# A change to a kernel

A Trainium2 kernel in raw Bass. Each change is traced through the code before it is run; then its result is given, and at the end why.

## The inputs

From the reference program:

~~~python
kernel_name = 'mk_gnn_ffn_d1_gnn_r32_45f451'
~~~

The reference program's inputs, by name, type and shape:

~~~text
x: float32 [3125, 256]
src: int32 [50000]
dst: int32 [50000]
edge_weight: float32 [50000]
L0_gnn_W1: float32 [256, 256]
L0_gnn_b1: float32 [256]
L0_gnn_W2: float32 [256, 256]
L0_gnn_b2: float32 [256]
L0_gnn_eps: float32 [1]
L0_gnn_offset: float32 [256]
L0_gnn_scale: float32 [256]
L0_ffn_Wr: float32 [256, 8]
L0_ffn_br: float32 [8]
L0_ffn_ln_g: float32 [8, 256]
L0_ffn_ln_b: float32 [8, 256]
L0_ffn_W1: float32 [8, 256, 1024]
L0_ffn_b1: float32 [8, 1024]
L0_ffn_W2: float32 [8, 1024, 256]
L0_ffn_b2: float32 [8, 256]
~~~

## The kernel

This version passes the check below. Parts that the changes do not touch are left out, as marked.

~~~python
from contextlib import ExitStack
import numpy as np
import concourse.bass as bass
from concourse import mybir
ALU = mybir.AluOpType
ACT = mybir.ActivationFunctionType
AX_X = mybir.AxisListType.X
F32 = mybir.dt.float32
F16 = mybir.dt.float16
BF16 = mybir.dt.bfloat16
I32 = mybir.dt.int32
U32 = mybir.dt.uint32
P = 128
def moe_gnn_program(nc, x, src, dst, edge_weight, gW1, gb1, gW2, gb2, geps, goffset, gscale,
                    Wr, br, ln_g, ln_b, W1, b1, W2, b2, out):
    N, D = x.shape
    E = src.shape[0]
    NE, _, H = W1.shape
    KC, HC = D // P, H // P
    NT = (N + P - 1) // P
    LAST = N - (NT - 1) * P
    NB = NT
    U = 8
# ... lines 24 to 34 left out
    KTOP = 2
    LN_EPS, GNN_EPS = 1e-5, 1e-10
    RC = KTOP * NT
    FT = (N * KTOP + NE * (P - 1)) // P
    FT += -FT % 4
    WSCALE = 32.0
    WE = 2 * KC * H
    assert WE == 2 * HC * D
    PREP2 = (S1 // U - 1 - 2 * NE) // 2
# ... lines 44 to 51 stand in the diff
        def sem(name):
            return ctx.enter_context(nc.semaphore(name))
        bank = [ctx.enter_context(nc.psum_tensor(f"bank{i}", [P, 512], F32)) for i in range(8)]
        Wall = sb("Wall", [P, 2 * NE * WE], F16)
        RA = sb("RA", [P, NT * D], F32)
        RB = sb("RB", [P, NT * D], F32)
        gbuf = sb("gbuf", [P, U, D], F32)
        stage = sb("stage", [P, KC * H], F32)
        W2BASE = NE * WE
        def f32view(t, at, n):
            return t[:, 2 * at:2 * (at + n)].bitcast(F32)
        w2f = W2BASE // 2
        x_in = f32view(Wall, w2f, NT * D).rearrange("p (t d) -> p t d", d=D)
        xl = f32view(Wall, w2f + NT * D, NT * D).rearrange("p (t d) -> p t d", d=D)
        acc = RA[:, :].rearrange("p (t d) -> p t d", d=D)
        h2, xn = acc, acc
        x1 = RB[:, :].rearrange("p (t d) -> p t d", d=D)
# ... lines 69 to 77 left out
        at = EC * PAY
# ... lines 79 to 83 left out
        lo_wt = RB[:, at:at + SR * P].rearrange("p (s n) -> p s n", s=SR)
        at += SR * P
        lo_rest = RB[:, at:at + SR * P // 2].bitcast(BF16).rearrange("p (s n) -> p s n", s=SR)
        at += SR * P // 2
        hi16 = RB[:, at:at + SR * SMAX // 2].bitcast(F16).rearrange("p (s n) -> p s n", s=SR)
# ... lines 89 to 91 left out
        at = w2f + 2 * NT * D
        for c in range(2):
            rec_i.append(f32view(Wall, at, SLOTS[c]).bitcast(I32))
            at += SLOTS[c]
            rec_f.append(f32view(Wall, at, 2 * SLOTS[c]).rearrange("p (c k) -> p c k", k=2))
            at += 2 * SLOTS[c]
        assert w2f + PREP2 * WE // 2 <= w2f + 2 * NT * D
# ... lines 99 to 105 stand in the diff
        xs = [RA[:, q * D:(q + 1) * D] for q in range(XR)]
        at = XR * D
        xhi, xlo, hhi, hlo, h32, ysb = [], [], [], [], [], []
        for q in range(2):
            for lst, n in ((xhi, D // 2), (xlo, D // 2), (hhi, H // 2), (hlo, H // 2)):
                lst.append(RA[:, at:at + n].bitcast(F16))
                at += n
            h32.append(RA[:, at:at + H])
            at += H
            ysb.append(RA[:, at:at + D])
            at += D
        assert at <= NT * D
        aggT, h1T, xT = ([stage[:, (2 * k + q) * D:(2 * k + q + 1) * D] for q in range(2)] for k in range(3))
        ident = sb("ident", [P, P], F32)
        ones = sb("ones", [P, P], F32)
        above = sb("above", [P, P], F32)
        upto = sb("upto", [32, 32], F32)
        iota_i = RA[:, 0:256].bitcast(I32)
        iota_f = sb("iota_f", [P, P], F32)
        iota_h = sb("iota_h", [P, 256], F16)
        tile_at = sb("tile_at", [P, NT], F32)
        part_i = sb("part_i", [P, 1], F32)
        zero_h = sb("zero_h", [P, 256], F16)
        one_h = sb("one_h", [P, 1], F16)
        one_b = sb("one_b", [3, P], BF16)
        Sw = sb("Sw", [P, 4, P], F32)
        pay_slot = sb("pay_slot", [P, 2, HALF, PAY], F32)
        idx_slot = sb("idx_slot", [P, U], I32)
        rec_slot = sb("rec_slot", [P, 2, HALF, 2], F32)
        blk_tab = [sb(f"blk_tab{c}", [1, SLOTS[c] // HALF], I32) for c in range(2)]
# ... lines 136 to 143 stand in the diff
        lnt = sb("lnt", [P, 4, NT], F32)
        rstd = sb("rstd", [P, NT], F32)
        nmr = sb("nmr", [P, NT], F32)
        mean1 = sb("mean1", [P, NT], F32)
        ends = sb("ends", [P, 1], F32)
        small = Sw[:, :, :].rearrange("p s n -> p (s n)")
        stats = small[:, 0:NT * 6].rearrange("p (t s) -> p t s", s=6)
        at = NT * 6
        cnt, cprev, first = (small[:, at + 32 * k:at + 32 * (k + 1)] for k in range(3))
        at += 96
        room_i, room_f = small[:, at:at + 33].bitcast(I32), small[:, at + 34:at + 67]
        at += 68
# ... lines 156 to 162 stand in the diff
        e_src, e_dst, e_tmp = ei
        ew = gbuf[:, 0:2, :].rearrange("p a d -> p (a d)")[:, 0:EC]
        blk_h = gbuf[:, 2:4, :].rearrange("p a d -> p (a d)")[:, 0:EC // 2].bitcast(F16)
        pos_i = gbuf[:, 6:8, :].rearrange("p a d -> p (a d)")[:, 0:CMAX].bitcast(I32)
        pos_j = gbuf[:, 6:8, :].rearrange("p a d -> p (a d)")[:, CMAX:2 * CMAX].bitcast(I32)
        rt = gbuf[:, :, :].rearrange("p a d -> p (a d)")
        def rslice(k, n):
            return rt[:, 200 * k:200 * k + n]
        lg = rslice(0, NT * NE).rearrange("p (t e) -> p t e", e=NE)
        eq = rslice(1, NT * NE).rearrange("p (t e) -> p t e", e=NE)
        cand = rslice(2, NT * NE).rearrange("p (t e) -> p t e", e=NE)
        topv = rslice(3, 2 * NT).rearrange("p (k t) -> p k t", k=2)
        topi = rslice(4, 2 * NT).rearrange("p (k t) -> p k t", k=2)
        r_ok = rslice(5, NT)
        r_e = rslice(6, NT)
# ... lines 178 to 186 stand in the diff
        var_ready = sem("var_ready")
        root_done = sem("root_done")
        x1_done = sem("x1_done")
        hhi_done = sem("hhi_done")
# ... lines 191 to 193 left out
        dve_step = sem("dve_step")
        act_step = sem("act_step")
        pool_step = sem("pool_step")
        xl_scaled = sem("xl_scaled")
# ... lines 198 to 204 stand in the diff
        room_ready = sem("room_ready")
        past_ready = sem("past_ready")
        table_mm = sem("table_mm")
        bias_mm = sem("bias_mm")
# ... lines 209 to 225 left out
        w_done = sem("w_done")
        b1_mm = sem("b1_mm")
        b1_free = sem("b1_free")
        mlp_in = sem("mlp_in")
# ... lines 230 to 239 left out
        norm_out = sem("norm_out")
        r_mm = sem("r_mm")
        r_out = sem("r_out")
        lg_mm = sem("lg_mm")
# ... lines 244 to 253 stand in the diff
        fx_split = sem("fx_split")
        up_mm = sem("up_mm")
        gelu_done = sem("gelu_done")
# ... lines 257 to 268 stand in the diff
            rows = E // pcols
            rest = E - rows * pcols
            sp.wait_ge(const_done, 1)
            for a, t in ((src, e_src), (dst, e_dst), (edge_weight, ew)):
                sp.dma_start(t[0:rows, 0:pcols], a[0:rows * pcols].rearrange("(p c) -> p c", c=pcols)
                             ).then_inc(edges_in, 16)
                sp.dma_start(t[rows:rows + 1, 0:rest], a[rows * pcols:E].rearrange("(p c) -> p c", p=1)
                             ).then_inc(edges_in, 16)
            sp.wait_ge(const_done, 2)
            sp.dma_start(x_in[:, 0:NT - 1, :], x[0:FULL, :].rearrange("(t p) d -> p t d", p=P)).then_inc(x_loaded, 16)
            sp.dma_start(x_in[0:LAST, NT - 1, :], x[FULL:N, :]).then_inc(x_loaded, 16)
# ... lines 280 to 282 left out
            sp.dma_start(rows_in[80:96, :], ln_b.rearrange("e (c p) -> (e c) p", p=P)).then_inc(small_in, 16)
            sp.dma_start(rows_in[96:98, :], gb1.rearrange("(c p) -> c p", p=P)).then_inc(small_in, 16)
            sp.dma_start(eps1[:, :], geps.partition_broadcast(P)).then_inc(small_in, 16)
            sp.dma_start(Wr_sb[:, :, :], Wr.rearrange("(c p) e -> p c e", p=P)).then_inc(small_in, 16)
# ... lines 287 to 302 stand in the diff
            w2_v = W2.rearrange("e (c p) d -> p e c d", p=P)
            with sp.Fori(0, NE) as e:
                sp.wait_ge(b1_mm, 2 * e + 2)
                sp.wait_ge(w_done, 2 * e + 2)
                sp.dma_start(stage[:, :].rearrange("p (a c h) -> p a c h", a=1, c=KC),
                             w1_v[:, bass.ds(e, 1), :, :]).then_inc(staged, 16)
            sp.wait_ge(b1_mm, 2 * NE + 2)
            with sp.Fori(0, PREP2) as e:
                sp.wait_ge(w_done, 2 + 2 * NE + 2 * e)
                sp.dma_start(stage[:, :].rearrange("p (a c d) -> p a c d", a=1, c=HC),
                             w2_v[:, bass.ds(e, 1), :, :]).then_inc(staged, 16)
# ... lines 314 to 346 stand in the diff
            def link(ins):
                steps[0] += 1
                ins.then_inc(pool_step, 1)
                pool.wait_ge(pool_step, steps[0])
# ... lines 351 to 353 left out
            pool.nop().then_inc(const_done, 1)
            link(pool.memset(x_in[:, NT - 1, :], 0.0))
            pool.nop().then_inc(const_done, 1)
            link(pool.iota(iota_i[:, 0:1], [[1, 1]], base=0, channel_multiplier=1))
            link(pool.tensor_copy(part_i[:, :], iota_i[:, 0:1]))
            link(pool.iota(iota_i[:, :], [[1, 256]], base=0, channel_multiplier=0))
# ... lines 360 to 365 stand in the diff
            pool.memset(ones[:, :], 1.0)
            pool.memset(above[:, :], 1.0)
            pool.memset(upto[:, :], 1.0)
            pool.memset(rows_in, 0.0)
            link(pool.memset(ident[:, :], 0.0))
            pool.affine_select(out=ident[:, :], in_=ident[:, :], compare_op=ALU.not_equal, fill=1.0, base=0,
# ... lines 372 to 376 left out
            pool.nop().then_inc(const_done, 1)
            pool.wait_ge(xl_stored, 32)
            def gathers(tiles, before):
                with pool.Fori(0, tiles // U) as i:
                    for j in range(U):
# ... lines 382 to 384 left out
                        pool.sem_inc(slot_claimed, 1)
                        pool.indirect_dma_start(
                            out=gbuf[:, j, :], out_offset=None, in_=xl_d,
                            in_offset=bass.IndirectOffsetOnAxis(ap=idx_slot[:, j:j + 1].bitcast(U32), axis=0),
# ... lines 389 to 392 left out
            pool.wait_ge(mlp_in, 80)
            for g in range(NT // G):
                rows = x1[:, G * g:G * (g + 1), :]
                pool.tensor_tensor(rows, rows, gof_bc.rearrange("p (a d) -> p a d", a=1).to_broadcast([P, G, D]),
                                   ALU.add).then_inc(x_shift, 1)
            for t in range(NT):
                pool.wait_ge(xn_coef, t // G + 1)
# ... lines 400 to 427 stand in the diff
            pe.nop().then_inc(sort_mm, SR)
            pe.nop().then_inc(b1_mm, 2)
            pe.nop().then_inc(agg_mm, U)
            pe.nop().then_inc(ft_mm, 2)
            pe.nop().then_inc(up_mm, 4)
            pe.nop().then_inc(down_mm, 2)
            pe.wait_ge(const_done, 3)
            misc = bank[7]
            def prefixes(nth, B, S):
                pe.wait_ge(counts_ready, nth)
                mm(misc[:, 0:B], above[:, :], cnt[:, 0:B], start=True, stop=True)
                mm(misc[:, 32:32 + B], ones[:, :], cnt[:, 0:B], start=True, stop=True)
                mm(misc[0:B, 64:65], cnt[:, 0:B], ones[:, 0:1], start=True, stop=True).then_inc(counts_mm, 1)
                pe.wait_ge(room_ready, nth)
                mm(misc[0:B, 96:97], upto[0:B, 0:B], room_f[0:B, 32:33], start=True, stop=True).then_inc(ends_mm, 1)
                pe.wait_ge(past_ready, nth)
                mm(misc[0:1, 128:128 + S], one_h32[0:B, :], past[0:B, 0:S], start=True, stop=True).then_inc(table_mm, 1)
# ... lines 445 to 449 left out
            nc.tensor.transpose(misc[:, 0:P], rows_in, ident[:, :]).then_inc(bias_mm, 1)
# ... lines 451 to 461 left out
            def agg_step(g, gi, j):
# ... lines 463 to 465 left out
                mm(bank[5 + j % 2][:, 0:D], Sw[:, j % 4, :], gbuf[:, j, :], start=True, stop=True).then_inc(agg_mm, 1)
# ... lines 467 to 492 left out
            pe.wait_ge(mlp_in, 80)
            for n in range(-2, NT + 2 * G + 2):
# ... lines 495 to 502 left out
                if 0 <= t < NT:
                    pe.wait_ge(norm_out, t + 1)
                    if t >= 2:
                        pe.wait_ge(r_out, t - 1)
                    for kc in range(KC):
                        m = nc.tensor.transpose(bank[5 + t % 2][:, kc * P:kc * P + P], xn[:, t, kc * P:kc * P + P], ident[:, :])
                    m.then_inc(r_mm, 1)
                t = n + 1
                if 0 <= t < NT:
                    pe.wait_ge(t_out, t + 1)
                    if t >= 2:
                        pe.wait_ge(h1_out, KC * (t - 1))
                    for oc in range(KC):
                        for kc in range(KC):
                            m = mm(bank[2 + t % 2][:, oc * P:oc * P + P], gw1[:, kc, oc * P:oc * P + P],
                                   aggT[t % 2][:, kc * P:kc * P + P], start=kc == 0, stop=kc == KC - 1)
                    m.then_inc(h1_mm, 1)
                t = n
                if 0 <= t < NT:
# ... lines 522 to 528 stand in the diff
                    m.then_inc(h2_mm, 1)
                t = n - 2 * G - 2
                if 0 <= t < NT:
                    pe.wait_ge(r_out, t + 1)
                    for kc in range(KC):
                        m = mm(misc[:, t * NE:(t + 1) * NE], xT[t % 2][:, kc * P:kc * P + P], Wr_sb[:, kc, :],
# ... lines 535 to 540 stand in the diff
                for kc in range(KC):
                    m = nc.tensor.transpose(bank[6 + q % 2][:, kc * P:kc * P + P], xs[q][:, kc * P:kc * P + P], ident[:, :])
                m.then_inc(ft_mm, 1)
            def expert(t):
                return pe.value_load(exp_tab[0:1, bass.ds(t, 1)], min_val=0, max_val=NE - 1)
            def up(t, q, ex):
                e = pe.snap(ex * WE)
                pe.wait_ge(fx_split, 2 + t + 1)
                for hb in range(2):
                    pe.wait_ge(gelu_done, 2 * t + hb + 1)
                    for hc in range(HC // 2 * hb, HC // 2 * (hb + 1)):
                        o = bank[2 * q + hb][:, (hc % 4) * P:(hc % 4) * P + P]
                        for kc in range(KC):
                            w = [Wall[:, bass.ds(e + (part * KC + kc) * H + hc * P, P)] for part in range(2)]
                            xh, xo = xhi[q][:, kc * P:kc * P + P], xlo[q][:, kc * P:kc * P + P]
                            mm(o, w[0], xh, start=kc == 0, stop=False)
                            mm(o, w[0], xo, start=False, stop=False)
                            m = mm(o, w[1], xh, start=False, stop=kc == KC - 1)
                    m.then_inc(up_mm, 1)
            def down(t, q, ex):
                ew2 = pe.snap(ex * WE + W2BASE)
                eb = pe.snap(ex * D)
                pe.wait_ge(y_out, t + 1)
                mm(bank[4 + q][:, 0:D], one_b[:, :], b2rows[:, bass.ds(eb, D)], start=True, stop=False)
                pe.wait_ge(h_split, 2 + t + 1)
                for hc in range(HC):
                    w = [Wall[:, bass.ds(ew2 + part * HC * D + hc * D, D)] for part in range(2)]
                    hh, hl = hhi[q][:, hc * P:hc * P + P], hlo[q][:, hc * P:hc * P + P]
                    mm(bank[4 + q][:, 0:D], hh, w[0], start=False, stop=False)
                    mm(bank[4 + q][:, 0:D], hh, w[1], start=False, stop=False)
# ... lines 571 to 577 stand in the diff
            with pe.Fori(0, FT // XR - 1) as i:
                ex = [expert(XR * i + q) for q in range(XR + 1)]
                for q in range(XR):
                    turn(XR * i + q + 2, (q + 2) % XR, i + 1 + (q + 2) // XR)
                    up(XR * i + q + 1, (q + 1) % 2, ex[q + 1])
                    down(XR * i + q, q % 2, ex[q])
            ex = [expert(t) for t in range(FT - XR, FT)]
            for q in range(XR):
                t = FT - XR + q
                if t + 2 < FT:
                    turn(t + 2, (t + 2) % XR, (t + 2) // XR + 1)
                if t + 1 < FT:
# ... lines 590 to 592 left out
        def _(act):
            steps = [0]
            def link(ins):
                steps[0] += 1
                ins.then_inc(act_step, 1)
                act.wait_ge(act_step, steps[0])
            act.nop().then_inc(gelu_done, 4)
# ... lines 600 to 606 left out
            with act.Fori(0, NT) as t:
                act.activation(xl[:, bass.ds(t, 1), :], x_in[:, bass.ds(t, 1), :], ACT.Identity,
                               bias=nmr[:, bass.ds(t, 1)], scale=rstd[:, bass.ds(t, 1)]).then_inc(xl_done, 1)
# ... lines 610 to 613 left out
            act.activation(biasT[:, :], bank[7][:, 0:P], ACT.Copy).then_inc(bias_mm, 1)
            def pay(col, h):
                act.activation(pay_slot[:, h, :, :].rearrange("p c k -> p (c k)"),
                               epay.rearrange("p c k -> p (c k)")[:, bass.ds(col * PAY, HALF * PAY)], ACT.Copy).then_inc(pay_ready, 1)
            def idx(c, col, j):
                act.activation(idx_slot[:, j:j + 2], rec_i[c][:, bass.ds(col, 2)], ACT.Copy).then_inc(idx_ready, 1)
            def rec(c, col, h):
                act.activation(rec_slot[:, h, :, :].rearrange("p c k -> p (c k)"),
                               rec_f[c].rearrange("p c k -> p (c k)")[:, bass.ds(col * 2, HALF * 2)], ACT.Copy).then_inc(rec_ready, 1)
            def pay_next(col, h):
                act.wait_ge(sort_built, col + HALF)
                act.wait_ge(words_built, col + HALF)
# ... lines 626 to 633 left out
            def words(col, s, rest):
                h, jj = s // HALF, s % HALF
                act.wait_ge(hot_built, col + 1)
# ... lines 637 to 683 left out
            def w1_high(m):
                act.wait_ge(staged, 16 * (m // 2 + 1))
                act.activation(Wall[:, bass.ds((m // 2) * WE + (m % 2) * H, H)], stage[:, bass.ds((m % 2) * H, H)], ACT.Copy,
                               scale=biasT[:, bass.ds(64 + m, 1)]).then_inc(w_hi, 1)
            def w2_high(m):
                act.wait_ge(staged, 16 * (NE + m // 2 + 1))
                act.activation(Wall[:, bass.ds(W2BASE + (m // 2) * WE + (m % 2) * H, H)], stage[:, bass.ds((m % 2) * H, H)],
                               ACT.Copy, scale=WSCALE).then_inc(w_hi, 1)
# ... lines 692 to 704 left out
            act.wait_ge(w_done, 2 + 2 * (NE + PREP2))
            for n in range(-2, NT + 2 * G + 2):
                t = n + 2
                if 0 <= t < NT:
# ... lines 709 to 711 left out
                    act.activation(aggT[t % 2], bank[t % 2][:, 0:D], ACT.Copy).then_inc(t_out, 1)
                t = n - 2 * G - 2
                if 0 <= t < NT:
                    act.wait_ge(r_mm, t + 1)
                    if t >= 2:
                        act.wait_ge(lg_mm, t - 1)
                    act.activation(xT[t % 2], bank[5 + t % 2][:, 0:D], ACT.Copy).then_inc(r_out, 1)
# ... lines 719 to 730 left out
                if 0 <= t < NT:
                    act.wait_ge(h2_mm, t + 1)
                    act.activation(h2[:, t, :], bank[4][:, 0:D], ACT.Relu).then_inc(h2_relu, 1)
            act.wait_ge(var_ready, 3 + NT // G)
            act.activation(lnt[:, 1, :], lnt[:, 3, :], ACT.Sqrt).then_inc(root_done, 1)
            act.wait_ge(top_ready, 1)
            act.activation(gate[:, 1, :], r_e, ACT.Exp).then_inc(exp_done, 1)
            act.wait_ge(x1_done, NT)
            with act.Fori(2 * PREP2, 2 * NE) as m:
                w2_high(m)
            def x_high(t, q):
                act.wait_ge(ft_mm, 2 + t + 1)
                act.wait_ge(up_mm, 2 * t + 2)
                act.activation(xhi[q], bank[6 + q][:, 0:D], ACT.Copy).then_inc(fx_hi, 1)
# ... lines 745 to 756 left out
            with act.Fori(0, FT // 2 - 1) as i:
# ... lines 758 to 760 left out
            gelu(FT - 1, 1)
        @block.vector
        def _(dve):
            steps = [0]
            def link(ins):
                steps[0] += 1
                ins.then_inc(dve_step, 1)
                dve.wait_ge(dve_step, steps[0])
            dve.nop().then_inc(agg_added, 2)
            dve.nop().then_inc(b1_free, 1)
# ... lines 771 to 778 stand in the diff
            link(dve.tensor_scalar(e_tmp, e_src, 7, None, ALU.arith_shift_right))
            link(dve.tensor_copy(blk_h, e_tmp))
            link(dve.tensor_scalar(e_src, e_src, P - 1, None, ALU.bitwise_and))
            link(dve.tensor_scalar(e_tmp, e_dst, 1, None, ALU.arith_shift_right))
            link(dve.tensor_scalar(nwords[:, :, 1], e_tmp, 1.0, None, ALU.add))
            link(dve.tensor_scalar(e_dst, e_dst, 1, 7, ALU.bitwise_and, ALU.arith_shift_left))
# ... lines 785 to 787 left out
            link(dve.tensor_tensor(ew, ew, wwords[:, :, 1], ALU.subtract))
            link(dve.tensor_copy(wwords[:, :, 0], ew))
            link(dve.tensor_tensor(epay[:, :, 4], ew, wwords[:, :, 0], ALU.subtract))
            def place(nth, B, T, oh, cum, work, S, pos, table, misc=bank[7]):
# ... lines 792 to 797 left out
                dve.nop().then_inc(counts_ready, 1)
# ... lines 799 to 808 left out
                dve.nop().then_inc(room_ready, 1)
# ... lines 810 to 817 left out
                dve.nop().then_inc(past_ready, 1)
# ... lines 819 to 821 left out
            def edge_places(c):
# ... lines 823 to 840 left out
                dve.nop().then_inc(payload_set, 1)
# ... lines 842 to 849 left out
            def refine(r_, v_, tmp):
# ... lines 851 to 853 left out
                link(dve.scalar_tensor_tensor(out=r_, in0=tmp, scalar=1.5, in1=r_, op0=ALU.add, op1=ALU.mult))
            def coefficients(nth, lo, hi):
                dve.wait_ge(root_done, nth)
                refine(rstd[:, lo:hi], lnt[:, 2, lo:hi], lnt[:, 1, lo:hi])
                link(dve.scalar_tensor_tensor(out=nmr[:, lo:hi], in0=lnt[:, 0, lo:hi], scalar=-0.5, in1=rstd[:, lo:hi],
                                              op0=ALU.mult, op1=ALU.mult))
            edge_places(0)
            dve.wait_ge(x_loaded, 32)
            with dve.Fori(0, NT) as t:
                dve.bn_stats(stats[:, bass.ds(t, 1), :].rearrange("p a s -> p (a s)"),
                             x_in[:, bass.ds(t, 1), :].rearrange("p a d -> p (a d)")).then_inc(stats_done, 1)
            dve.wait_ge(stats_done, NT)
            moments(0, NT)
            link(dve.tensor_scalar(lnt[:, 2, :], lnt[:, 2, :], LN_EPS, None, ALU.add))
            dve.nop().then_inc(var_ready, 1)
# ... lines 869 to 874 stand in the diff
                dve.tensor_scalar(lo_hot[:, s, :], iota_h[:, 0:P], p_[0], None, ALU.is_equal).then_inc(hot_built, 1)
                if rest:
                    dve.tensor_scalar(lo_rest[:, s, :], iota_h[:, 0:P], p_[0], p_[4], ALU.is_equal, ALU.mult)
                dve.tensor_scalar(hi16[:, s, 0:S], iota_h[:, 0:S], p_[1], None, ALU.is_equal).then_inc(sort_built, 1)
            def records(c):
# ... lines 880 to 883 left out
                link(dve.tensor_scalar(odd, bank[1][:, 0:S], float(P), None, ALU.is_ge))
                link(dve.scalar_tensor_tensor(out=twice, in0=bank[0][:, 0:S], scalar=2.0, in1=odd, op0=ALU.mult, op1=ALU.add))
                link(dve.tensor_scalar(rec_i[c], twice, -2.0, 0.0, ALU.add, ALU.max))
                link(dve.scalar_tensor_tensor(out=rec_f[c][:, :, 0], in0=odd, scalar=-float(P), in1=bank[1][:, 0:S],
                                              op0=ALU.mult, op1=ALU.add))
# ... lines 889 to 893 left out
                dve.nop().then_inc(recs_taken, 1)
# ... lines 895 to 904 left out
            def sw_build(g, j):
                dve.wait_ge(agg_mm, g + 5)
                r = rec_slot[:, j // HALF, j % HALF, :]
                dve.tensor_scalar(Sw[:, j % 4, :], iota_f[:, 0:P], r[:, 0:1], r[:, 1:2], ALU.is_equal, ALU.mult).then_inc(sw_built, 1)
# ... lines 909 to 911 left out
            def agg_add(g, b, j):
# ... lines 913 to 915 left out
                dve.tensor_tensor(a, a, bank[5 + j % 2][:, 0:D], ALU.add).then_inc(agg_added, 1)
# ... lines 917 to 939 left out
            def w1_low(m):
                dve.wait_ge(w_hi, m + 1)
                at = (m // 2) * WE + (m % 2) * H
                dve.scalar_tensor_tensor(out=Wall[:, bass.ds(at + KC * H, H)],
                                         in0=stage[:, bass.ds((m % 2) * H, H)], scalar=biasT[:, bass.ds(64 + m, 1)],
                                         in1=Wall[:, bass.ds(at, H)], op0=ALU.mult, op1=ALU.subtract).then_inc(w_done, 1)
                dve.wait_ge(b1_mm, 2 + m + 1)
                dve.tensor_tensor(b1T[:, bass.ds(m * (HC // 2), HC // 2)], biasT[:, bass.ds(m * (HC // 2), HC // 2)],
                                  bank[7][:, 0:HC // 2], ALU.add).then_inc(b1_free, 1)
            def w2_low(m):
                dve.wait_ge(w_hi, 2 * NE + m + 1)
                at = W2BASE + (m // 2) * WE + (m % 2) * H
                dve.scalar_tensor_tensor(out=Wall[:, bass.ds(at + 2 * H, H)], in0=stage[:, bass.ds((m % 2) * H, H)],
                                         scalar=WSCALE, in1=Wall[:, bass.ds(at, H)],
                                         op0=ALU.mult, op1=ALU.subtract).then_inc(w_done, 1)
            dve.wait_ge(bias_mm, 2)
            link(dve.tensor_scalar(biasT[:, 64:80], biasT[:, 64:80], WSCALE, None, ALU.mult))
            dve.nop().then_inc(g_scaled, 1)
# ... lines 958 to 968 left out
            dve.wait_ge(mlp_in, 80)
            nstat = NT
            def row_stats(rows, t):
                dve.bn_stats(stats[:, t, :], rows[:, t, :]).then_inc(stats_done, 1)
            for n in range(NT + G + 1):
                u = n - G
                if n > 0 and n % G == 0:
                    g = n // G - 1
                    coefficients(2 + g, G * max(g - 1, 0), min(G * (g + 1), NT))
                    if g:
                        dve.nop().then_inc(xn_coef, 1)
                if 0 <= u < NT:
                    dve.scalar_tensor_tensor(out=h2[:, u, :], in0=h2[:, u, :], scalar=mean1[:, u:u + 1], in1=gsc_bc,
                                             op0=ALU.subtract, op1=ALU.mult).then_inc(centred, 1)
                if 0 <= u < NT:
                    dve.wait_ge(centred, u + 1)
                    dve.wait_ge(x_shift, u // G + 1)
                    dve.scalar_tensor_tensor(out=x1[:, u, :], in0=h2[:, u, :], scalar=rstd[:, u:u + 1], in1=x1[:, u, :],
                                             op0=ALU.mult, op1=ALU.add).then_inc(x1_done, 1)
                    dve.wait_ge(x1_done, u + 1)
# ... lines 989 to 994 left out
                if n % G == G - 1:
# ... lines 996 to 1009 left out
                    dve.nop().then_inc(var_ready, 1)
            dve.nop().then_inc(var_ready, 1)
            dve.wait_ge(root_done, 3 + NT // G)
            refine(lnt[:, 1, :], lnt[:, 3, :], lnt[:, 2, :])
            link(dve.tensor_tensor(lnt[:, 1, :], lnt[:, 1, :], lnt[:, 3, :], ALU.mult))
            dve.wait_ge(lg_mm, NT)
# ... lines 1016 to 1018 left out
            link(dve.tensor_tensor(lg, bank[7][:, 0:NT * NE].rearrange("p (t e) -> p t e", e=NE), bc_e(lnt[:, 1, :]), ALU.mult))
            link(dve.tensor_tensor(lg, lg, br_bc[:, :].rearrange("p (a e) -> p a e", a=1).to_broadcast([P, NT, NE]), ALU.add))
            link(dve.tensor_scalar(r_ok, tile_at[:, 0:NT], part_i[:, 0:1], float(N), ALU.add, ALU.is_lt))
            for k in range(KTOP):
                link(dve.tensor_reduce(topv[:, k, :], lg, AX_X, ALU.max))
                link(dve.tensor_tensor(eq, lg, bc_e(topv[:, k, :]), ALU.is_lt))
                link(dve.scalar_tensor_tensor(out=cand, in0=eq, scalar=float(NE), in1=e_row, op0=ALU.mult, op1=ALU.add))
                link(dve.tensor_reduce(topi[:, k, :], cand, AX_X, ALU.min))
                link(dve.tensor_tensor(eq, e_row, bc_e(topi[:, k, :]), ALU.is_equal))
                if k == 0:
                    link(dve.scalar_tensor_tensor(out=lg, in0=eq, scalar=-3.0e38, in1=lg, op0=ALU.mult, op1=ALU.add))
                link(dve.tensor_tensor(oh[:, :, k * NT:(k + 1) * NT].rearrange("p b t -> p t b"), eq, bc_e(r_ok), ALU.mult))
            link(dve.tensor_tensor(r_e, topv[:, 1, :], topv[:, 0, :], ALU.subtract))
# ... lines 1032 to 1064 stand in the diff
                dve.tensor_tensor(xlo[q], bank[6 + q][:, 0:D], xhi[q], ALU.subtract).then_inc(fx_split, 1)
            def h_parts(t, q):
                dve.wait_ge(gelu_done, 4 + 2 * t + 2)
                dve.wait_ge(down_mm, t + 1)
                dve.tensor_copy(hhi[q], h32[q]).then_inc(hhi_done, 1)
                dve.wait_ge(hhi_done, t + 1)
# ... lines 1071 to 1078 stand in the diff
            with dve.Fori(0, FT // 2 - 1) as i:
                for q in range(2):
                    x_low(2 * i + q + 2, q)
                    h_parts(2 * i + q + 1, 1 - q)
                    y_rows(2 * i + q, q, i)
# ... lines 1084 to 1098 stand in the diff
    from concourse.bass_utils import run_bass_kernel_spmd as _run
    nc = _bacc.Bacc("TRN2", target_bir_lowering=False, num_devices=1,
                    dynamic_dma_scratch_size=20480)
    arrays, args = {}, []
    for name, a in inputs.items():
        a = np.ascontiguousarray(a)
        arrays[f"in_{name}"] = a
        args.append(nc.dram_tensor(f"in_{name}", a.shape, mybir.dt.from_np(a.dtype), kind="ExternalInput").ap())
    out = nc.dram_tensor("out_dram", _OUT[0], F32, kind="ExternalOutput").ap()
# ... lines 1108 to 1110 left out
~~~

## The check

Each version is built for the chip and then run in the instruction-level simulator with its race detector on. The run must end, and the outputs must be finite and agree with the reference within bounds. A version can fail by a data race, a semaphore race, a deadlock, NaN or inf, wrong values, a read of memory that it has not written, or a refusal by the build. The simulator fills memory that was never written with NaN and refuses most reads of bytes that still belong to an earlier tile.

## Change 1, to the kernel above

~~~diff
--- before.py
+++ after.py
@@ -44,8 +44,9 @@
     G = 5
     assert NT % G == 0 and 0 < PREP2 < NE
     xl_d = nc.dram_tensor("xl_d", (N, D), F32, kind="Internal").ap()
-    xs_d = nc.dram_tensor("xs_d", (FT * P, D), F32, kind="Internal").ap()
-    ys_d = nc.dram_tensor("ys_d", (FT * P, D), F32, kind="Internal").ap()
+    xn_d = nc.dram_tensor("xn_d", (N + P, D), F32, kind="Internal").ap()
+    sum_d = nc.dram_tensor("sum_d", (N + P, D), F32, kind="Internal").ap()
+    biasrow_d = nc.dram_tensor("biasrow_d", (3, (NE + 1) * D), BF16, kind="Internal").ap()
     with ExitStack() as ctx:
         def sb(name, shape, dt):
             return ctx.enter_context(nc.sbuf_tensor(name, shape, dt))
@@ -99,7 +100,7 @@
         gw1 = f32view(Wall, at, KC * D).rearrange("p (c n) -> p c n", c=KC)
         gw2 = f32view(Wall, at + KC * D, KC * D).rearrange("p (c n) -> p c n", c=KC)
         at += 2 * KC * D
-        gb2_row = f32view(Wall, at, D)[0:1, :]
+        gb2_rows = f32view(Wall, at, D // 2).bitcast(BF16)[0:3, :]
         gsc_bc, gof_bc = (f32view(Wall, at + k * D, D) for k in range(1, 3))
         assert at + 3 * D <= NE * WE
         XR = 4
@@ -136,8 +137,13 @@
         exp_tab = sb("exp_tab", [1, FT], I32)
         biasT = sb("biasT", [P, P], F32)
         b1T = sb("b1T", [P, NE * HC], F32)
-        b2raw = gbuf[0:3, :, :].rearrange("p a d -> p (a d)")
+        BC = (NE + 1) * D // P
+        b2raw = sb("b2raw", [P, BC], F32)
+        b2parts = sb("b2parts", [P, 3, BC], BF16)
         b2rows = stage[0:3, 0:NE * D // 2].bitcast(BF16)
+        spare = sb("spare", [P, 1], F32)
+        slot_tok = sb("slot_tok", [P, FT], I32)
+        slot_gate = sb("slot_gate", [P, FT], F32)
         eps1 = sb("eps1", [P, 1], F32)
         Wr_sb = sb("Wr_sb", [P, KC, NE], F32)
         br_bc = sb("br_bc", [P, NE], F32)
@@ -156,7 +162,6 @@
         past = small[0:32, at:at + P].bitcast(F16)
         blk_row = stage[0:1, 1600:1600 + SMAX]
         assert at + P <= 4 * P
-        pos_u = sb("pos_u", [P, RC], I32)
         gate = sb("gate", [P, 2, NT], F32)
         rows_in = stage[:, 0:P]
         ei = [stage[:, (k + 1) * 400:(k + 1) * 400 + EC].bitcast(I32) for k in range(3)]
@@ -178,9 +183,13 @@
         r_oh = rt[:, 1400:1400 + NE * RC // 2].bitcast(F16)
         r_cum = rt[:, 1600:1600 + NE * RC // 2].bitcast(F16)
         r_tmp = rt[:, 800 + 50:800 + 50 + NT]
-        r_pos = stage[:, 512:512 + NE * RC]
-        pos_f = stage[:, 1024:1024 + RC]
-        bwork = stage[0:3, NE * D // 2:NE * D]
+        r_pos = rt[:, 0:NE * RC]
+        pos_f = rslice(2, RC)
+        pos_hi, pos_lo, node_no = (rt[:, 450 + 50 * k:450 + 50 * k + RC] for k in range(3))
+        pos_n = rslice(3, RC).bitcast(I32)
+        slot_lo = RB[:, :].rearrange("p (c n) -> p c n", n=P)
+        slot_hi = RA[:, 0:RC * 2 * FT].rearrange("p (c k n) -> p c k n", k=2, n=FT)
+        SCH = RC // 5
         edges_in = sem("edges_in")
         x_loaded = sem("x_loaded")
         stats_done = sem("stats_done")
@@ -198,7 +207,7 @@
         xl_done = sem("xl_done")
         acc_set = sem("acc_set")
         xl_stored = sem("xl_stored")
-        xs_zeroed = sem("xs_zeroed")
+        spare_zeroed = sem("spare_zeroed")
         counts_ready = sem("counts_ready")
         counts_mm = sem("counts_mm")
         ends_mm = sem("ends_mm")
@@ -244,10 +253,13 @@
         top_ready = sem("top_ready")
         exp_done = sem("exp_done")
         pos_ready = sem("pos_ready")
-        router_done = sem("router_done")
+        rows_stored = sem("rows_stored")
+        slot_lo_built = sem("slot_lo_built")
+        slot_hi_built = sem("slot_hi_built")
+        slots_mm = sem("slots_mm")
+        slots_ready = sem("slots_ready")
         b2_in = sem("b2_in")
         b2_ready = sem("b2_ready")
-        scattered = sem("scattered")
         xs_in = [sem(f"xs_in{q}") for q in range(XR)]
         ft_mm = sem("ft_mm")
         fx_hi = sem("fx_hi")
@@ -257,12 +269,11 @@
         h_split = sem("h_split")
         down_mm = sem("down_mm")
         y_out = sem("y_out")
-        y_stored = [sem(f"y_stored{q}") for q in range(2)]
-        combined_in = [sem(f"combined_in{j}") for j in range(U)]
-        combined = sem("combined")
+        y_added = [sem(f"y_added{q}") for q in range(2)]
         out_done = sem("out_done")
         block = ctx.enter_context(nc.Block())
         FULL = (NT - 1) * P
+        STORES = 16 * 2 * (NT // G + 1)
         @block.sync
         def _(sp):
             pcols = EC_FULL
@@ -287,16 +298,22 @@
             sp.dma_start(br_bc[:, :], br.partition_broadcast(P)).then_inc(small_in, 16)
             sp.dma_start(gw1, gW1.rearrange("(c p) n -> p c n", p=P)).then_inc(mlp_in, 16)
             sp.dma_start(gw2, gW2.rearrange("(c p) n -> p c n", p=P)).then_inc(mlp_in, 16)
-            sp.dma_start(gb2_row, gb2.rearrange("(a d) -> a d", a=1)).then_inc(mlp_in, 16)
+            sp.dma_start(b2raw[:, 0:BC - KC], b2.rearrange("e d -> (e d)").rearrange("(p c) -> p c", p=P)).then_inc(b2_in, 16)
+            sp.dma_start(b2raw[:, BC - KC:BC], gb2.rearrange("(p c) -> p c", p=P)).then_inc(b2_in, 16)
             sp.dma_start(gsc_bc, gscale.partition_broadcast(P)).then_inc(mlp_in, 16)
             sp.dma_start(gof_bc, goffset.partition_broadcast(P)).then_inc(mlp_in, 16)
             sp.wait_ge(xl_done, NT)
             sp.dma_start(xl_d[0:FULL, :].rearrange("(t p) d -> p t d", p=P), xl[:, 0:NT - 1, :]).then_inc(xl_stored, 16)
             sp.dma_start(xl_d[FULL:N, :], xl[0:LAST, NT - 1, :]).then_inc(xl_stored, 16)
             zrow = zero_h[:, :].bitcast(F32)
-            for h in range(2):
-                sp.dma_start(xs_d[:, h * P:(h + 1) * P].rearrange("(t p) d -> p t d", p=P),
-                             zrow.rearrange("p (a d) -> p a d", a=1).to_broadcast([P, FT, P])).then_inc(xs_zeroed, 16)
+            for rows in (xn_d, sum_d):
+                for h in range(KC):
+                    sp.dma_start(rows[N:N + P, h * P:(h + 1) * P], zrow).then_inc(spare_zeroed, 16)
+            sp.wait_ge(b2_ready, 1)
+            sp.dma_start(biasrow_d[:, 0:NE * D].rearrange("k (p c) -> p k c", p=P), b2parts[:, :, 0:BC - KC]).then_inc(b2_in, 16)
+            sp.dma_start(biasrow_d[:, NE * D:].rearrange("k (p c) -> p k c", p=P), b2parts[:, :, BC - KC:BC]).then_inc(b2_in, 16)
+            sp.wait_ge(b2_in, 64)
+            sp.dma_start(gb2_rows, biasrow_d[:, NE * D:]).then_inc(mlp_in, 16)
             sp.wait_ge(recs_taken, 1)
             sp.wait_ge(bias_mm, 2)
             w1_v = W1.rearrange("e (c p) h -> p e c h", p=P)
@@ -314,33 +331,27 @@
             sp.wait_ge(recs_taken, 2)
             sp.dma_start(x1[:, 0:NT - 1, :], x[0:FULL, :].rearrange("(t p) d -> p t d", p=P)).then_inc(x_again, 16)
             sp.dma_start(x1[0:LAST, NT - 1, :], x[FULL:N, :]).then_inc(x_again, 16)
-            sp.wait_ge(router_done, 1)
-            sp.dma_start(b2raw, b2.rearrange("e d -> (e d)").partition_broadcast(3)).then_inc(b2_in, 16)
+            for g in range(NT // G):
+                for rows, dst_d, ready in ((x1, sum_d, x1_done), (xn, xn_d, norm_out)):
+                    sp.wait_ge(ready, G * (g + 1))
+                    last = g == NT // G - 1
+                    full = G - 1 if last else G
+                    at = g * G * P
+                    sp.dma_start(dst_d[at:at + full * P, :].rearrange("(t p) d -> p t d", p=P),
+                                 rows[:, G * g:G * g + full, :]).then_inc(rows_stored, 16)
+                    if last:
+                        sp.dma_start(dst_d[FULL:N, :], rows[0:LAST, NT - 1, :]).then_inc(rows_stored, 16)
+            sp.wait_ge(lg_mm, NT)
             with sp.Fori(0, NE - PREP2) as e:
                 sp.wait_ge(w_done, 2 + 2 * NE + 2 * PREP2 + 2 * e)
                 sp.dma_start(stage[:, :].rearrange("p (a c d) -> p a c d", a=1, c=HC),
                              w2_v[:, bass.ds(e + PREP2, 1), :, :]).then_inc(staged, 16)
-            xs_v = xs_d.rearrange("(t p) d -> t p d", p=P)
-            ys_v = ys_d.rearrange("(t p) d -> t p d", p=P)
-            sp.wait_ge(scattered, 16 * RC)
-            for q in range(XR):
-                sp.dma_start(xs[q], xs_v[q]).then_inc(xs_in[q], 16)
-            with sp.Fori(0, FT // XR - 1) as i:
-                for q in range(XR):
-                    sp.wait_ge(ft_mm, 2 + XR * i + q + 1)
-                    sp.dma_start(xs[q], xs_v[bass.ds(XR * i + q + XR, 1), :, :].rearrange("a p d -> p (a d)")
-                                 ).then_inc(xs_in[q], 16)
-                    sp.wait_ge(y_out, 2 + XR * i + q + 1)
-                    sp.dma_start(ys_v[bass.ds(XR * i + q, 1), :, :].rearrange("a p d -> p (a d)"), ysb[q % 2]
-                                 ).then_inc(y_stored[q % 2], 16)
-            for q in range(XR):
-                sp.wait_ge(y_out, 2 + FT - XR + q + 1)
-                sp.dma_start(ys_v[FT - XR + q], ysb[q % 2]).then_inc(y_stored[q % 2], 16)
-            for t in range(NT):
-                n = P if t < NT - 1 else LAST
-                sp.wait_ge(combined, 2 * (t + 1))
-                sp.dma_start(out[t * P:t * P + n, :], x1[0:n, t, :]).then_inc(out_done, 16)
-            sp.wait_ge(out_done, 16 * NT)
+            sp.wait_ge(w_done, 2 + 4 * NE)
+            sp.dma_start(b2rows, biasrow_d[:, 0:NE * D]).then_inc(b2_in, 16)
+            for q in range(2):
+                sp.wait_ge(y_added[q], 16 * (FT // 2 + 1))
+            sp.dma_start(out, sum_d[0:N, :]).then_inc(out_done, 16)
+            sp.wait_ge(out_done, 16)
         @block.gpsimd
         def _(pool):
             steps = [0]
@@ -360,6 +371,7 @@
             pool.tensor_copy(iota_f[:, :], iota_i[:, 0:P])
             pool.tensor_copy(iota_h[:, :], iota_i[:, :])
             pool.tensor_scalar(tile_at[:, :], iota_i[:, 0:NT], float(P), None, ALU.mult)
+            pool.tensor_scalar(spare[:, :], part_i[:, :], float(N + 1), None, ALU.add)
             pool.memset(zero_h[:, :], 0.0)
             pool.memset(one_h[:, :], 1.0)
             pool.memset(one_b[:, :], 1.0)
@@ -400,28 +412,31 @@
                 pool.tensor_scalar(xn[:, t, :], x1[:, t, :], rstd[:, t:t + 1], nmr[:, t:t + 1],
                                    ALU.mult, ALU.add).then_inc(norm_out, 1)
             pool.wait_ge(pos_ready, 1)
-            pool.wait_ge(norm_out, NT)
-            pool.wait_ge(xs_zeroed, 32)
-            for k in range(KTOP):
-                for t in range(NT):
-                    n = P if t < NT - 1 else LAST
-                    pool.indirect_dma_start(
-                        out=xs_d, out_offset=bass.IndirectOffsetOnAxis(
-                            ap=pos_u[0:n, k * NT + t:k * NT + t + 1].bitcast(U32), axis=0),
-                        in_=xn[0:n, t, :], in_offset=None).then_inc(scattered, 16)
-            pool.wait_ge(y_stored[0], 16 * (FT // 2 + 1))
-            pool.wait_ge(y_stored[1], 16 * (FT // 2 + 1))
-            for t in range(NT):
-                n = P if t < NT - 1 else LAST
-                for k in range(KTOP):
-                    g = KTOP * t + k
-                    if g >= U:
-                        pool.wait_ge(combined, g - U + 1)
-                    pool.indirect_dma_start(
-                        out=gbuf[0:n, g % U, :], out_offset=None, in_=ys_d,
-                        in_offset=bass.IndirectOffsetOnAxis(
-                            ap=pos_u[0:n, k * NT + t:k * NT + t + 1].bitcast(U32), axis=0),
-                    ).then_inc(combined_in[g % U], 16)
+            pool.wait_ge(rows_stored, STORES)
+            for c in range(RC // SCH):
+                col = slice(c * SCH, (c + 1) * SCH)
+                pool.tensor_tensor(slot_lo[:, col, :],
+                                   iota_f[:, :].rearrange("p (a n) -> p a n", a=1).to_broadcast([P, SCH, P]),
+                                   pos_lo[:, col].rearrange("p (c a) -> p c a", a=1).to_broadcast([P, SCH, P]),
+                                   ALU.is_equal).then_inc(slot_lo_built, 1)
+            pool.wait_ge(slots_ready, 1)
+            pool.wait_ge(spare_zeroed, 64)
+            def node_rows(t):
+                return bass.IndirectOffsetOnAxis(ap=slot_tok[:, t:t + 1].bitcast(U32), axis=0)
+            def gather(t):
+                pool.indirect_dma_start(out=xs[t % XR], out_offset=None, in_=xn_d, in_offset=node_rows(t)
+                                        ).then_inc(xs_in[t % XR], 16)
+            for t in range(XR):
+                gather(t)
+            for t in range(FT):
+                if t + XR < FT:
+                    pool.wait_ge(ft_mm, 2 + t + 1)
+                    gather(t + XR)
+                pool.wait_ge(y_out, 2 + t + 1)
+                if t:
+                    pool.wait_ge(y_added[(t - 1) % 2], 16 * ((t - 1) // 2 + 2))
+                pool.indirect_dma_start(out=sum_d, out_offset=node_rows(t), in_=ysb[t % 2], in_offset=None,
+                                        compute_op=ALU.add).then_inc(y_added[t % 2], 16)
         @block.tensor
         def _(pe):
             mm = nc.tensor.matmul
@@ -522,7 +537,7 @@
                     pe.wait_ge(h1_out, KC * (t + 1))
                     if t >= 1:
                         pe.wait_ge(h2_relu, t)
-                    mm(bank[4][:, 0:D], ones[0:1, :], gb2_row, start=True, stop=False)
+                    mm(bank[4][:, 0:D], one_b[:, :], gb2_rows, start=True, stop=False)
                     for kc in range(KC):
                         m = mm(bank[4][:, 0:D], h1T[t % 2][:, kc * P:kc * P + P], gw2[:, kc, :],
                                start=False, stop=kc == KC - 1)
@@ -535,6 +550,13 @@
                                start=kc == 0, stop=kc == KC - 1)
                     m.then_inc(lg_mm, 1)
             prefixes(3, NE, FT)
+            for c in range(RC):
+                if c % SCH == 0:
+                    pe.wait_ge(slot_lo_built, c // SCH + 1)
+                    pe.wait_ge(slot_hi_built, c // SCH + 1)
+                m = mm(bank[0][:, 0:2 * FT], slot_lo[:, c, :], slot_hi[:, c, :, :].rearrange("p k n -> p (k n)"),
+                       start=c == 0, stop=c == RC - 1)
+            m.then_inc(slots_mm, 1)
             def turn(t, q, n):
                 pe.wait_ge(xs_in[q], 16 * n)
                 pe.wait_ge(fx_split, t + 1)
@@ -571,7 +593,7 @@
                     m = mm(bank[4 + q][:, 0:D], hl, w[0], start=False, stop=hc == HC - 1)
                 m.then_inc(down_mm, 1)
             pe.wait_ge(w_done, 2 + 4 * NE)
-            pe.wait_ge(b2_ready, 1)
+            pe.wait_ge(b2_in, 80)
             turn(0, 0, 1)
             turn(1, 1, 1)
             up(0, 0, expert(0))
@@ -771,8 +793,8 @@
             dve.nop().then_inc(fx_split, 2)
             dve.nop().then_inc(h_split, 2)
             dve.nop().then_inc(y_out, 2)
-            dve.nop().then_inc(y_stored[0], 16)
-            dve.nop().then_inc(y_stored[1], 16)
+            dve.nop().then_inc(y_added[0], 16)
+            dve.nop().then_inc(y_added[1], 16)
             dve.nop().then_inc(w_done, 2)
             dve.wait_ge(const_done, 3)
             dve.wait_ge(edges_in, 96)
@@ -869,6 +891,13 @@
             coefficients(1, 0, NT)
             dve.nop().then_inc(xl_scaled, 1)
             edge_places(1)
+            dve.wait_ge(b2_in, 32)
+            link(dve.tensor_scalar(b2raw[:, 0:BC - KC], b2raw[:, 0:BC - KC], WSCALE, None, ALU.mult))
+            for k in range(3):
+                link(dve.tensor_copy(b2parts[:, k, :], b2raw[:, :]))
+                if k < 2:
+                    link(dve.tensor_tensor(b2raw[:, :], b2raw[:, :], b2parts[:, k, :], ALU.subtract))
+            dve.nop().then_inc(b2_ready, 1)
             def sort_build(c, h, jj, s, S, rest):
                 dve.wait_ge(sort_mm, c + 1)
                 p_ = [pay_slot[:, h, jj, k:k + 1] for k in range(PAY)]
@@ -1032,33 +1061,39 @@
             dve.nop().then_inc(top_ready, 1)
             place(3, NE, RC, oh, r_cum.rearrange("p (b t) -> p b t", b=NE), r_pos.rearrange("p (b t) -> p b t", b=NE),
                   FT, pos_f, exp_tab[:, :])
-            link(dve.tensor_copy(pos_u[:, :], pos_f))
+            link(dve.tensor_copy(pos_n, pos_f))
+            link(dve.tensor_scalar(pos_n, pos_n, P - 1, None, ALU.bitwise_and))
+            link(dve.tensor_copy(pos_lo, pos_n))
             dve.nop().then_inc(pos_ready, 1)
+            link(dve.tensor_tensor(pos_hi, pos_f, pos_lo, ALU.subtract))
+            link(dve.tensor_scalar(pos_hi, pos_hi, 1.0 / P, None, ALU.mult))
             dve.wait_ge(exp_done, 1)
             link(dve.tensor_scalar(gate[:, 0, :], gate[:, 1, :], 1.0, None, ALU.add))
             link(dve.reciprocal(gate[:, 0, :], gate[:, 0, :]))
             link(dve.tensor_tensor(gate[:, 1, :], gate[:, 1, :], gate[:, 0, :], ALU.mult))
-            dve.nop().then_inc(router_done, 1)
+            link(dve.tensor_scalar(r_e, tile_at[:, 0:NT], part_i[:, 0:1], 1.0, ALU.add, ALU.add))
+            for k in range(KTOP):
+                link(dve.tensor_tensor(node_no[:, k * NT:(k + 1) * NT], r_e, r_ok, ALU.mult))
+                link(dve.tensor_tensor(gate[:, k, :], gate[:, k, :], r_ok, ALU.mult))
+            dve.wait_ge(rows_stored, STORES)
+            gates = gate[:, :, :].rearrange("p k t -> p (k t)")
+            for c in range(RC // SCH):
+                col = slice(c * SCH, (c + 1) * SCH)
+                per = lambda a: a[:, col].rearrange("p (c a) -> p c a", a=1).to_broadcast([P, SCH, FT])
+                node_hot, gate_hot = slot_hi[:, col, 0, :], slot_hi[:, col, 1, :]
+                link(dve.tensor_tensor(node_hot, iota_f[:, 0:FT].rearrange("p (a n) -> p a n", a=1).to_broadcast([P, SCH, FT]),
+                                       per(pos_hi), ALU.is_equal))
+                link(dve.tensor_tensor(gate_hot, node_hot, per(gates), ALU.mult))
+                link(dve.tensor_tensor(node_hot, node_hot, per(node_no), ALU.mult))
+                dve.nop().then_inc(slot_hi_built, 1)
             with dve.Fori(2 * PREP2, 2 * NE) as m:
                 w2_low(m)
-            dve.wait_ge(b2_in, 16)
-            dve.wait_ge(w_done, 2 + 4 * NE)
-            half = NE * D // 2
-            for a in range(2):
-                raw, parts = b2raw[:, a * half:(a + 1) * half], b2rows[:, a * half:(a + 1) * half]
-                link(dve.tensor_scalar(raw, raw, WSCALE, None, ALU.mult))
-                link(dve.tensor_copy(parts, raw))
-                link(dve.tensor_tensor(bwork, raw, parts, ALU.subtract))
-                link(dve.tensor_scalar(raw, raw, ident[0:3, 0:1], None, ALU.mult))
-                link(dve.scalar_tensor_tensor(out=raw, in0=bwork, scalar=ident[0:3, 1:2], in1=raw,
-                                              op0=ALU.mult, op1=ALU.add))
-                link(dve.tensor_copy(parts, bwork))
-                link(dve.tensor_tensor(bwork, bwork, parts, ALU.subtract))
-                link(dve.scalar_tensor_tensor(out=raw, in0=bwork, scalar=ident[0:3, 2:3], in1=raw,
-                                              op0=ALU.mult, op1=ALU.add))
-                link(dve.tensor_copy(parts, raw))
-            dve.nop().then_inc(b2_ready, 1)
-            dve.wait_ge(scattered, 16 * RC)
+            dve.wait_ge(slots_mm, 1)
+            link(dve.tensor_scalar(slot_gate[:, :], bank[0][:, 0:FT], 0.5, spare[:, 0:1], ALU.is_lt, ALU.mult))
+            link(dve.scalar_tensor_tensor(out=slot_tok[:, :], in0=bank[0][:, 0:FT], scalar=-1.0, in1=slot_gate[:, :],
+                                          op0=ALU.add, op1=ALU.add))
+            link(dve.tensor_scalar(slot_gate[:, :], bank[0][:, FT:2 * FT], 1.0 / WSCALE, None, ALU.mult))
+            dve.nop().then_inc(slots_ready, 1)
             def x_low(t, q):
                 dve.wait_ge(fx_hi, t + 1)
                 dve.wait_ge(up_mm, 2 * t + 2)
@@ -1071,8 +1106,8 @@
                 dve.tensor_tensor(hlo[q], h32[q], hhi[q], ALU.subtract).then_inc(h_split, 1)
             def y_rows(t, q, n):
                 dve.wait_ge(down_mm, 2 + t + 1)
-                dve.wait_ge(y_stored[q], 16 * (n + 1))
-                dve.tensor_scalar(ysb[q], bank[4 + q][:, 0:D], 1.0 / WSCALE, None, ALU.mult).then_inc(y_out, 1)
+                dve.wait_ge(y_added[q], 16 * (n + 1))
+                dve.tensor_scalar(ysb[q], bank[4 + q][:, 0:D], slot_gate[:, bass.ds(t, 1)], None, ALU.mult).then_inc(y_out, 1)
             x_low(0, 0)
             x_low(1, 1)
             h_parts(0, 0)
@@ -1084,15 +1119,6 @@
             h_parts(FT - 1, 1)
             y_rows(FT - 2, 0, FT // 2 - 1)
             y_rows(FT - 1, 1, FT // 2 - 1)
-            for t in range(NT):
-                n = P if t < NT - 1 else LAST
-                for k in range(KTOP):
-                    g = KTOP * t + k
-                    dve.wait_ge(combined_in[g % U], 16 * (g // U + 1))
-                    if k:
-                        dve.wait_ge(combined, g)
-                    dve.scalar_tensor_tensor(out=x1[0:n, t, :], in0=gbuf[0:n, g % U, :], scalar=gate[0:n, k, t:t + 1],
-                                             in1=x1[0:n, t, :], op0=ALU.mult, op1=ALU.add).then_inc(combined, 1)
 _OUT = ((3125, 256), "float32")
 def kernel(**inputs):
     import concourse.bacc as _bacc
~~~

### Trace

1. Hunks in order.
 - `xs_d`, `ys_d` become `xn_d`, `sum_d` (N+P rows) and `biasrow_d`.
 - `gb2_row` (fp32) becomes `gb2_rows` (3 bf16 rows in `Wall`).
 - New SBUF: `b2raw`, `b2parts`, `spare`, `slot_tok`, `slot_gate`. `pos_u` goes.
 - `r_pos`, `pos_f` move from `stage` to `gbuf`. `slot_lo` lies over RB, `slot_hi` over RA.
 - Semaphores are renamed, and `STORES` is added.
 - SP: bias round trip, spare-row zeroing, row stores, a `lg_mm` wait, the `b2rows` load, one output copy.
 - Pool: `slot_lo`, gathers from `xn_d`, accumulating scatters into `sum_d`.
 - PE: bf16 gb2 matmul, slot matmuls in bank 0, `b2_in` 80.
 - DVE: bias split, slot position and gate work, `slot_hi`, slot tables, gated `y_rows`. The combine loop goes.

2. Sizes. N=3125, D=256, so NT=25, LAST=53, KC=2. The columns 64:80 of `biasT` give NE=8, and columns 0:64 fit HC=8, H=1024. RC=50; FT=(6250+1016)//128=56; BC=9*256/128=18; SCH=10. `slot_lo` takes 50*128=6400 floats, exactly RB. `slot_hi` takes 50*112=5600 of RA's 6400.
 Space: Wall 131072, RA and RB 51200, gbuf and stage 16384, together 198656. The limit is 229376-20480=208896, leaving 10240. Constants through `one_b` are 3562 (512*3+128+512+512+100+4+512+2+256), Sw 2048, slots about 256, `exp_tab` 224, biasT and b1T 768, new tensors 72+108+4+224+224=632, the LN and router tensors about 1004. That is about 8500, plus two `blk_tab` of roughly 256 each (S1 below about 264 by the PREP2 assert). About 1 KiB remains; the net growth is 432 bytes.

3. Bias path. `b2raw[:, 0:16]` and `[:, 16:18]` load with 16 each, and DVE waits `b2_in` 32. Nothing else can add before `b2_ready`. The b2 part is scaled by 32, gb2 is not. Each copy and subtraction is linked. SP writes `biasrow_d` twice, reaching 64, waits 64, then loads `gb2_rows` [3,256]; 128 fp32 words are 256 bf16. Does `mlp_in` still reach 80? gw1, gw2, gsc, gof and gb2_rows make five. `one_b` [3,P] and [3,256] are both bf16 with K=3, and the fp32 matmuls add onto the same fp32 bank 4.
 Could SP's wait for `b2_ready` close a cycle? DVE signals after `edge_places(1)`. Its inputs are edges already loaded, and ACT's `xl` work follows `xl_scaled`, signalled earlier. `xl_d` stores are issued before the wait. No printed line makes DVE need later SP work there.

4. `b2rows` in `stage`. SP waits `w_done` 2+4*NE=34, which is 2+16+16: every read of staged weights by ACT and DVE is over. The load brings `b2_in` to 80, and PE waits 80.

5. Early staging. SP now waits `lg_mm` NT rather than `router_done`. xT, aggT and h1T are dead by then, and `r_pos`, `pos_f` have left `stage`. Hidden lines of `place` could touch `blk_row`, which lies in `stage`; the printed call passes `exp_tab` as table, and those lines cannot be judged.

6. gbuf aliases. `r_pos` 0:400 covers lg and eq, both dead once `oh` and `r_e` exist. `pos_f` 400:450, `pos_hi` 450:500, `pos_lo` 500:550, `node_no` 550:600 cover cand. `pos_n` 600:650 covers topv, already consumed. `r_ok` 1000, `r_e` 1200, `r_oh` 1400 and `r_cum` 1600 are clear. DVE rewrites `r_e` only after `exp_done`, so ACT has read it.

7. Row stores. Groups g=0..3 store five tiles each; g=4 stores tiles 20..23 at rows 2560:3072 and then 53 rows. This is 5*2+2=12 DMAs, 192=STORES. The x1 rows are final at `x1_done`, xn at `norm_out`. `spare_zeroed` has 2*2 DMAs=64.

8. Overwriting RA and RB. Pool writes RB after `pos_ready` and `rows_stored` 192: DVE's reads of x1 and the store reads are over, and Pool's own reads preceded `norm_out`. DVE writes RA after the same wait and after its `lg_mm` NT wait, which covers PE's transposes of xn. Both sides are ordered.

9. Slot mathematics. Column c=k*NT+t fits gate, node_no and pos_f alike. Output[lo, hi] holds node+1 and gate. For chunk 0 PE waits both builds at 1; chunk 2 (c=20) at 3; chunk 4 (c=40) at 5. `gate_hot` is linked before `node_hot` is overwritten. An empty slot gives 0, so slot_tok=-1+(N+1+p)=N+p, within N+P. Token 0 gives 1-1=0. Values to 3125 are one-hot sums, far below fp32's limit.
 Might padding rows inject NaN, now that all 128 partitions contract? Their factors are multiplied by `r_ok`, which would not remove a NaN. But the exp argument is second minus first, at most 0. A finite bad position times zero adds nothing.

10. Bank 0. Its earlier reader ACT finished before `t_out`. `up(0)` writes bank 0 only after `fx_split` 3, which needs gather 0, hence `slots_ready`, hence DVE's reads of bank 0. The same chain orders `xs`, `xhi` and `h32` writes over `slot_hi`. PSUM is one input of each DVE instruction; Pool's operands are all SBUF.

11. Scatter loop. t=0: gathers 0..3 were issued; `ft_mm` 3, gather 4, `y_out` 3, scatter 0, `y_added[0]` 32. t=1 waits `y_added[0]` 32. t=2 waits `y_added[1]` 32. t=55 waits `y_added[0]` 16*29. `y_rows(2)` waits 32, after scatter 0 released ysb[0]. Final counts are 16*29 each, as SP waits. Does down(t) need a gather not yet issued? It follows turn(t+2), and gather t+2 was issued before Pool's `y_out` wait. For t≥52 no gather remains.
 The Trainium skill's DMA page says duplicates in one accumulating DMA lose additions, and overlapping accumulates must be separated. A tile belongs to one expert, a token picks an expert once, spare rows differ by partition, and successive scatters wait for completion. Accumulation is issued by Pool, as it must be.

12. End and gates. The output copy waits both y_added counts; x1 entered `sum_d` before any add through `rows_stored`. `slot_gate` carries gate/32, matching scaled W2 and b2; its first use as scratch is linked before the rewrite. `slot_gate[:, bass.ds(t, 1)]` has the form of the `biasT` scalar operand. Pool's `is_equal` in tensor_tensor: the Trainium skill does not say whether it is refused; elementwise work there is allowed generally.

13. Weighing. No fault followed from the printed lines. Remaining doubts are the Pool comparison, hidden lines of `place`, and the narrow space. The riskiest new access is the accumulating scatter into `sum_d`, closed by `pool.wait_ge(y_added[(t - 1) % 2], 16 * ((t - 1) // 2 + 2))`. The forecast is a pass.

Verdict before the run: it passes the check (chance of passing: 82 in 100).

### Result

The version was refused by the build.

~~~text
AssertionError: tensor_tensor on nc.gpsimd: is_equal with in0 dt.float32, in1 dt.float32 and out dt.float32 has no Pool-engine datapath: with a floating-point out the Pool engine runs only pow, or add, subtract and mult on floating-point inputs (neuron-cc: NCC_IBIR766 "the Pool engine only supports pow/add/subtract/mult for float TensorTensor", or NCC_IXCG966 / NCC_IXCG083 when in0 is a 32- or 64-bit integer); use nc.vector.tensor_tensor
  line 1134, in kernel: moe_gnn_program(nc, *args, out)
  line 355, in moe_gnn_program: @block.gpsimd
  line 418, in _: pool.tensor_tensor(slot_lo[:, col, :],
~~~

## Trying a fix

The message refuses `pool.tensor_tensor(slot_lo[:, col, :], ...)` at line 418: `is_equal` with float32 inputs and output has no Pool datapath, where a float output permits pow, or add, subtract and mult on float inputs. The change put this one-hot comparison on Pool; trace step 12 only left its legality open. No other printed Pool `tensor_tensor` compares: the `x1` shift uses `ALU.add`. With PE's waits unchanged, a repair must supply the same 0/1 block and one `slot_lo_built` increment for each of the five chunks. The Vector loop over `range(RC // SCH)` already builds `node_hot` by a broadcast `is_equal`, behind `rows_stored` 192, so it is the natural place. That wait also orders writes over RB: Pool's `x1` reads precede `norm_out`, and SP's stores are counted.

~~~diff
--- before.py
+++ after.py
@@ -414,10 +414,4 @@
             pool.wait_ge(pos_ready, 1)
             pool.wait_ge(rows_stored, STORES)
-            for c in range(RC // SCH):
-                col = slice(c * SCH, (c + 1) * SCH)
-                pool.tensor_tensor(slot_lo[:, col, :],
-                                   iota_f[:, :].rearrange("p (a n) -> p a n", a=1).to_broadcast([P, SCH, P]),
-                                   pos_lo[:, col].rearrange("p (c a) -> p c a", a=1).to_broadcast([P, SCH, P]),
-                                   ALU.is_equal).then_inc(slot_lo_built, 1)
             pool.wait_ge(slots_ready, 1)
             pool.wait_ge(spare_zeroed, 64)
@@ -1086,4 +1080,8 @@
                 link(dve.tensor_tensor(gate_hot, node_hot, per(gates), ALU.mult))
                 link(dve.tensor_tensor(node_hot, node_hot, per(node_no), ALU.mult))
+                dve.tensor_tensor(slot_lo[:, col, :],
+                                  iota_f[:, :].rearrange("p (a n) -> p a n", a=1).to_broadcast([P, SCH, P]),
+                                  pos_lo[:, col].rearrange("p (c a) -> p c a", a=1).to_broadcast([P, SCH, P]),
+                                  ALU.is_equal).then_inc(slot_lo_built, 1)
                 dve.nop().then_inc(slot_hi_built, 1)
             with dve.Fori(2 * PREP2, 2 * NE) as m:
~~~

The comparison takes a form that the Vector engine already uses for `node_hot`, and no float comparison by `tensor_tensor` remains on Pool. Each chunk still raises `slot_lo_built` once, so PE's waits from 1 to 5 are met, and no space is added. The build stopped at Pool, so later refusals may have been hidden, such as in the accumulating scatter or the small bf16 copies. Hidden lines of `place` and the narrow space remain; a pass is more likely than not. Chance of passing: 77 in 100.

The patched version stopped with an error in the simulator.

~~~text
RuntimeError: Attempt to update semaphore #189 y_added0 in software dma but it must start at 0 and instead its value is 16
~~~

### A second try, on top of the first

The first try worked for its own fault: the build now goes through, and another fault that it hid shows. The simulator refuses the software DMA that updates `y_added0`: its semaphore must start at 0 but holds 16. The 16 is the head start of `dve.nop().then_inc(y_added[0], 16)`. Before the change `y_stored` was raised by SP's stores; now Pool's accumulating scatter raises the renamed semaphore, and the kept nop spoils its start. `y_added[1]` has the same slip. One repair is to drop both nops and lower every count by 16: SP's end to 28 scatters per slot, Pool's wait to the scatters through t-1, and `y_rows` to n earlier scatters. The new `xs_in` use by Pool has no printed head start.

~~~diff
--- before.py
+++ after.py
@@ -350,5 +350,5 @@
             sp.dma_start(b2rows, biasrow_d[:, 0:NE * D]).then_inc(b2_in, 16)
             for q in range(2):
-                sp.wait_ge(y_added[q], 16 * (FT // 2 + 1))
+                sp.wait_ge(y_added[q], 16 * (FT // 2))
             sp.dma_start(out, sum_d[0:N, :]).then_inc(out_done, 16)
             sp.wait_ge(out_done, 16)
@@ -429,5 +429,5 @@
                 pool.wait_ge(y_out, 2 + t + 1)
                 if t:
-                    pool.wait_ge(y_added[(t - 1) % 2], 16 * ((t - 1) // 2 + 2))
+                    pool.wait_ge(y_added[(t - 1) % 2], 16 * ((t - 1) // 2 + 1))
                 pool.indirect_dma_start(out=sum_d, out_offset=node_rows(t), in_=ysb[t % 2], in_offset=None,
                                         compute_op=ALU.add).then_inc(y_added[t % 2], 16)
@@ -788,6 +788,4 @@
             dve.nop().then_inc(h_split, 2)
             dve.nop().then_inc(y_out, 2)
-            dve.nop().then_inc(y_added[0], 16)
-            dve.nop().then_inc(y_added[1], 16)
             dve.nop().then_inc(w_done, 2)
             dve.wait_ge(const_done, 3)
@@ -1105,5 +1103,5 @@
             def y_rows(t, q, n):
                 dve.wait_ge(down_mm, 2 + t + 1)
-                dve.wait_ge(y_added[q], 16 * (n + 1))
+                dve.wait_ge(y_added[q], 16 * n)
                 dve.tensor_scalar(ysb[q], bank[4 + q][:, 0:D], slot_gate[:, bass.ds(t, 1)], None, ALU.mult).then_inc(y_out, 1)
             x_low(0, 0)
~~~

Both semaphores now start at 0 and only Pool's scatters raise them. For t=0 and 1, `y_rows` waits for 0; t=2 waits for 16, scatter 0; t=55 waits for 16*27. SP ends at 16*28 on each, so all three waits keep their meaning. The new risk is a register wait for 0 in the first loop turn. Later stages, the values above all, may still hide a fault, but the traced arithmetic supports a pass. Chance of passing: 84 in 100.

The patched version passed the check.

The run confirms that both refusals are gone and that the counts without the head start hold; the patched version was not run on a chip. The patch cures both faults for the check. It gives up Pool building `slot_lo` beside the Vector engine's `slot_hi`, since both now stand in one Vector loop. Pool's waits for `pos_ready` and `rows_stored` remain, though its building loop is gone. The register wait for 0 was tested only together with the other hunks.

## Why change 1 failed

The rule that decides the first refusal comes from the message: an ALU operation may be legal in a tensor_tensor on one engine and have no datapath on another. Before the change, every printed tensor_tensor comparison stood on the Vector engine, and the printed Pool call added.

The second fault has a rule of its own. The Trainium skill's page "DMA: Bandwidth & Descriptors" asks for a dedicated semaphore for a DMA, at zero when the DMA first uses it. The simulator enforced this when a software DMA, one issued from Pool, came to update the semaphore. In the starting kernel the same head start stood on `y_stored`, which SP's stores raised, and that version passes. The change moved the completion count to Pool's scatters and kept the head start. The build had stopped first, so the run could not show this.

On a chip. The build refuses this version, so no program exists and nothing reaches a chip.

The trace in hindsight. Step 12 reached the deciding operation, Pool's `is_equal` in a tensor_tensor, and let it go with the words "elementwise work there is allowed generally". That the operation was therefore legal was assumed: an engine that takes elementwise work need not take every ALU operation. Step 10 checked only that Pool's operands are in SBUF, not that the operation is legal.

The printed code gave a hint, though no proof: the Pool tensor_tensor call shown in the old kernel uses `ALU.add`, while every printed tensor_tensor comparison stands on DVE. The new call was the first of its kind among the printed Pool lines.

Step 11 counted `y_added` correctly, 16*29 with the initial 16, but did not ask whether that initial 16 was still allowed once the DMA came from Pool. The count was consistent, so arithmetic alone could not show the fault. The diff renamed `y_stored` to `y_added` and at the same time changed the issuer from SP to Pool, which was the point to check. The patched version starts both semaphores at 0 and ends at 16*28.

To carry over. When an elementwise tensor_tensor is put on the Pool engine, check the ALU operation together with the dtypes: with a floating-point output the message allows only pow, or add, subtract and mult on floating-point inputs. When a Pool DMA raises a semaphore, whether a new one or one that an SP store raised before, check that it starts at zero as well as that its counts agree. Step 13 did list the Pool comparison as a doubt, yet called the accumulating scatter the riskiest access and still forecast a pass. An open legality question about a newly introduced instruction form should weigh on the forecast and not be closed by general remarks about the engine.
